# A change to a kernel

A Trainium2 kernel in raw Bass. Each change is traced through the code before it is run; then its result is given, and at the end why.

## The inputs

From the reference program:

~~~python
kernel_name = 'mk_adaln_attn_ffn_d1_seqx_r8_79da38'
~~~

The reference program's inputs, by name, type and shape:

~~~text
x: float32 [8, 128, 512]
itok_Bx16_0_63: int32 [8, 16]
itok_B_207_1644: int32 [8]
itok_B_1_14: int32 [8]
L0_cond_Wq: float32 [4096, 512]
L0_cond_Wk: float32 [1024, 512]
L0_cond_Wv: float32 [1024, 512]
L0_cond_Wo: float32 [512, 4096]
L0_cond_q_norm_w: float32 [128]
L0_cond_k_norm_w: float32 [128]
L0_cond_k_cache: float32 [64, 32, 8, 128]
L0_cond_v_cache: float32 [64, 32, 8, 128]
L0_attn_w_gate: float32 [1376, 512]
L0_attn_w_up: float32 [1376, 512]
L0_attn_w_down: float32 [512, 1376]
L0_cond2_weight: float32 [16, 512, 512]
L0_ffn_packed_w: int32 [131072]
L0_ffn_packed_b: int32 [256]
L0_ffn_scale_w: float32 []
L0_ffn_scale_b: float32 []
~~~

## The kernel

This version passes the check below. Parts that the changes do not touch are left out, as marked.

~~~python
import math
from contextlib import ExitStack
import concourse.bass as bass
from concourse import mybir
F32 = mybir.dt.float32
F32R = mybir.dt.float32r
BF16 = mybir.dt.bfloat16
I32 = mybir.dt.int32
U32 = mybir.dt.uint32
U16 = mybir.dt.uint16
ALU = mybir.AluOpType
ACT = mybir.ActivationFunctionType
P = 128
B, S, DM = 8, 128, 512
D, HQ, HK = 128, 32, 8
# ... lines 16 to 25 left out
STEPS = HK * B
# ... lines 27 to 29 left out
FI = 1376
DROP = FI // 2
FCH = [(i * P, min(P, FI - i * P)) for i in range((FI + P - 1) // P)]
# ... lines 33 to 37 left out
W_PIECES = [(slice(0, 2), slice(0, GQ)), (slice(2, NK), slice(0, GQ)), (slice(0, NK), slice(GQ, GW))]
WO_HALVES = [slice(0, REP // 2), slice(REP // 2, REP)]
ALL_BANKS = range(len(BANKS3))
LAST_BANK = len(BANKS3) - 1
# ... lines 42 to 46 left out
STEP_SIZES = (650.0, 900.0, 1200.0)
# ... lines 48 to 50 left out
ALL_ADDED = STEPS
TAIL = STEPS - 3
WG_FREE = (STEPS - 6, STEPS - 4, STEPS - 3, STEPS - 2)
FIRST = 3
# ... lines 55 to 65 left out
def wait(eng, sem, n):
    if n > 0:
        eng.wait_ge(sem, n)
def at_most(n):
    return min(n, STEPS)
def aligned(at):
    return -(-at // 32) * 32
def product3(pe, out, left, right, start, stop):
    pe.matmul(out, left[0], right[0], start=start, stop=False)
    pe.matmul(out, left[0], right[1], start=False, stop=False)
    return pe.matmul(out, left[1], right[0], start=False, stop=stop)
def adaln_attn_ffn(nc, xt, xn, lens, pages, ids, wqkv, wo, qw, kw, kc, vc, wg, wu, wd, wa, pw, pb, scales,
                   consts, out):
    with ExitStack() as whole:
        def semaphore(name):
            return whole.enter_context(nc.semaphore(name))
# ... lines 82 to 88 stand in the diff
        pages_in = semaphore("pages_in")
# ... lines 90 to 102 left out
        wo_lo_done = [semaphore(f"wo_lo_done{n}") for n in range(2)]
# ... lines 104 to 110 stand in the diff
        mask_done = semaphore("mask_done")
# ... lines 112 to 148 left out
        acc_added = semaphore("acc_added")
# ... lines 150 to 152 left out
        with ExitStack() as phase1:
            sb = tensors(phase1)
            ps = lambda name, n: phase1.enter_context(nc.psum_tensor(name, [P, n], F32))
# ... lines 156 to 224 left out
        wd_in = semaphore("wd_in")
        wa_in = semaphore("wa_in")
        xn_in = semaphore("xn_in")
        out_done = semaphore("out_done")
        wu_hi_done = semaphore("wu_hi_done")
# ... lines 230 to 236 stand in the diff
        upped = semaphore("upped")
        silu_done = semaphore("silu_done")
# ... lines 239 to 252 stand in the diff
        x1_turned = semaphore("x1_turned")
# ... lines 254 to 265 left out
        res_done = semaphore("res_done")
# ... lines 267 to 270 left out
        with ExitStack() as phase2:
            sb = tensors(phase2)
            ps = lambda name, n: phase2.enter_context(nc.psum_tensor(name, [P, n], F32))
            gu_ps = [ps(f"gu_ps{j}", 1536) for j in (1, 0)][::-1]
            turn2_ps, out_ps = ps("turn2_ps", 512), ps("out_ps", 512)
            NF = len(FCH)
            def placed(at):
                def place(name, shape, dt=F32, size=4):
                    here = nc.alloc_sbuf_tensor_at(name, [P, *shape], dt, offset=at[0])
                    at[0] = aligned(at[0] + math.prod(shape) * size)
                    return here
                return place
            def twice(at, name, shape):
                return [nc.alloc_sbuf_tensor_at(name + kind, [P, *shape], dt, offset=at)
                        for kind, dt in (("_raw", F32), ("_lo", F32R))]
            big = NK * FI * 4
            wg_raw, wg_lo = twice(weights_at, "wg", [NK, FI])
            wg_hi = nc.alloc_sbuf_tensor_at("wg_hi", [P, NK, FI], F32R, offset=weights_at + big)
            wu_raw, wu_lo = twice(weights_at + 2 * big, "wu", [NK, FI])
# ... lines 290 to 319 stand in the diff
            assert rest[0] <= small_at
            small = placed([phase1_end])
            scl = small("scl", [2])
            ids_sb = small("ids_sb", [B], I32)[0:1, :]
            sum_m = [small(f"sum_m{j}", [1]) for j in range(2)]
# ... lines 325 to 337 stand in the diff
            was = with_last(wa_sb, "wa", [NK, DM])
            assert last_at[0] <= weights_at + 2 * big
            turn_pss = [turn2_ps[:, :], gu_ps[0][:, 0:512]]
            out_pss = [out_ps[:, :], gu_ps[0][:, 512:1024]]
            HALVES = [slice(0, DM // 2), slice(DM // 2, DM)]
            down_last_ps = [gu_ps[0][:, 512:512 + DM // 2], gu_ps[1][:, 0:DM // 2]]
            turn_last_ps = [gu_ps[0][:, 0:DM // 2], gu_ps[1][:, 512:512 + DM // 2]]
            adapted_last_ps = [gu_ps[0][:, 1024:1024 + DM // 2], gu_ps[1][:, 1024:1024 + DM // 2]]
            def own(i):
# ... lines 347 to 355 stand in the diff
                def _(sp):
# ... lines 357 to 361 left out
                    for n, (ks, cols) in enumerate(W_PIECES):
                        sp.dma_start(w_raw[:, ks, cols], wqkv[0, :, ks, cols]).then_inc(w0_in[n], 16)
                    sp.dma_start(qkw[:, 0, :], qw).then_inc(table_in, 16)
                    sp.dma_start(qkw[:, 1, :], kw).then_inc(table_in, 16)
                    sp.dma_start(x_raw[:, 1:FIRST, :, :], xt_b[:, 1:FIRST, :, :]).then_inc(x_in[1], 16)
# ... lines 367 to 383 left out
                    sp.wait_ge(kv_projected, STEPS - B + 1)
                    sp.dma_start(wg_raw[:, 2:NK, :], wg[:, 2:NK, :]).then_inc(wg_in[1], 16)
                    sp.wait_ge(kv_projected, STEPS)
                    sp.dma_start(wu_raw[:, :, :], wu).then_inc(wu_in, 16)
# ... lines 388 to 398 stand in the diff
                        t = own(b)
# ... lines 400 to 405 left out
                        if not t:
                            wait(sp, res_done, b)
# ... lines 408 to 414 stand in the diff
                @block.gpsimd
                def _(pool):
# ... lines 417 to 421 left out
                    pool.tensor_scalar(idx[:, 0, :], pages_i[:, :], float(PSIZE * HK), cst[:, C_LANE:C_LANE + 1],
                                       ALU.mult, ALU.add).then_inc(idx_ready, 1)
# ... lines 424 to 453 left out
                    def norms(s, b):
                        wait(pool, squares_done, s + 1)
                        pool.tensor_tensor(ss_eps[:, :], ss[:, :], eps[:, :], ALU.add).then_inc(eps_added, 1)
# ... lines 457 to 460 left out
                    def step(s, b, g):
# ... lines 462 to 464 left out
                        if live(s + 3):
# ... lines 466 to 482 stand in the diff
# ... lines 483 to 486 left out
                        pool.tensor_tensor(x1s[t][:, :], x1s[t][:, :], xns[t][:, :], ALU.add).then_inc(x1_done, 1)
                    def add_bias(i):
                        t = own(i)
                        wait(pool, x1_done, i + 1)
                        pool.tensor_tensor(xns[t][:, :], x1s[t][:, :], bias[:, :], ALU.add).then_inc(x1b_done, 1)
# ... lines 492 to 496 left out
                    def add_int4(i):
# ... lines 498 to 512 stand in the diff
# ... lines 513 to 520 left out
                    def signed_weights():
                        lo, hi = slice(0, D // 2), slice(D // 2, D)
# ... lines 523 to 528 left out
                    def table(n, group, part):
# ... lines 530 to 533 left out
                        to = ((qa, qb), (ka, kb))[n][part]
# ... lines 535 to 554 left out
# ... lines 555 to 561 stand in the diff
                    last_tile(B - 1)
                @block.tensor
                def _(pe):
# ... lines 565 to 634 left out
                    def values(s, b, j):
                        if j == 0:
                            wait(pe, v_lo_done, s + 1)
                            if s == 0:
                                wait(pe, kv_copied, FIRST)
                        wait(pe, p_lo_done[j], s + 1)
                        at = (b + j) % 2
# ... lines 642 to 645 left out
                    def project_o(s, b, g):
# ... lines 647 to 653 stand in the diff
                            at = slice(h * P, (h + 1) * P)
                            last = product3(pe, proj_ps[:, :], (ot_hi[:, at], ot_lo[:, at]),
# ... lines 656 to 662 left out
                    def step(s, b, g):
# ... lines 664 to 731 left out
                    def front(i):
# ... lines 733 to 739 stand in the diff
                            last = pe.transpose(front_ps[i][:, k * P:(k + 1) * P], acc[:, i, k * P:(k + 1) * P], ident)
                        last.then_inc(c_turned, 1)
                    def products(j, w, bank, ks):
                        at, n = BANKS3[bank]
# ... lines 744 to 748 left out
                    def gate(i, bank, ks=range(NK)):
                        first, end = (1, 0) if i == 1 else (0, LAST_BANK)
# ... lines 751 to 772 left out
                    def turn_h(i, n):
# ... lines 774 to 813 stand in the diff
# ... lines 814 to 857 left out
                    def turn_y(i):
# ... lines 859 to 865 stand in the diff
# ... lines 866 to 874 left out
                    def second_tile(i):
# ... lines 876 to 878 left out
# ... lines 879 to 885 stand in the diff
# ... lines 886 to 970 left out
                def _(act):
# ... lines 972 to 1120 left out
                    def steps_ahead():
# ... lines 1122 to 1154 left out
                        split_x(4)
# ... lines 1156 to 1173 stand in the diff
                        wait(act, h_turned[n], i + 1)
# ... lines 1175 to 1185 stand in the diff
                        wait(act, downed, i + 1)
                        if i == 0:
                            act.wait_ge(unpacked, UNPACKED)
                        act.activation(x1s[t][:, :], out_pss[t], ACT.Copy).then_inc(down_copied, 1)
                    def copy_x1(i):
# ... lines 1191 to 1193 left out
                        act.activation(x1s[t][:, :], turn_pss[t], ACT.Copy).then_inc(x1_copied, 1)
                    def copy_y(i):
# ... lines 1196 to 1202 stand in the diff
                        wait(act, y_turned, i + 1)
                        act.activation(ys[t][:, :], turn_pss[t], ACT.Copy).then_inc(yt_copied, 1)
                        wait(act, yt_copied, i + 1)
                        act.activation(yt_his[t][:, :], ys[t][:, :], ACT.Copy).then_inc(yt_hi_done, 1)
                    def scale_int4(i):
                        t = own(i)
# ... lines 1209 to 1226 stand in the diff
                        act.activation(ys[1][:, at], adapted_last_ps[half], ACT.Copy).then_inc(y_copied, 1)
                    def round_y_last(half):
                        wait(act, y_turned, B + half)
                        at = HALVES[half]
                        act.activation(yt_his[1][:, at], turn_last_ps[half], ACT.Copy).then_inc(yt_hi_done, 1)
# ... lines 1232 to 1248 left out
                    act.activation(warm[:, :], eps[:, 0:1], ACT.Sin)
# ... lines 1250 to 1255 stand in the diff
                    for i in range(1, B - 1):
# ... lines 1257 to 1259 left out
                def _(dve):
# ... lines 1261 to 1265 left out
                    def split_w(g, n):
                        ks, cols = W_PIECES[n]
                        wait(dve, w_hi_done[n], g + 1)
                        dve.tensor_tensor(w_lo[:, ks, cols], w_raw[:, ks, cols], w_hi[:, ks, cols].bitcast(F32),
                                          ALU.subtract).then_inc(w_lo_done[n], 1)
# ... lines 1271 to 1277 left out
                    lo, hi = slice(0, D // 2), slice(D // 2, D)
# ... lines 1279 to 1285 stand in the diff
                        wait(dve, ropeq_done, s)
# ... lines 1287 to 1292 left out
                    def add_q(s, b):
                        wait(dve, ropeq_parts, s + 1)
                        dve.tensor_tensor(rot_q[:, b % 2, :, :], rot_q[:, b % 2, :, :], rot_b[:, 0:REP, :], ALU.add)\
                            .then_inc(ropeq_done, 1)
# ... lines 1297 to 1303 stand in the diff
                        wait(dve, kv_copied, s + 1)
# ... lines 1305 to 1357 left out
                    def split_probs(s, b, j):
                        wait(dve, p_hi_done[j], s + 1)
                        at = (b + j) % 2
# ... lines 1361 to 1366 left out
                    def add_up(s, b):
# ... lines 1368 to 1374 left out
                        added.then_inc(acc_added, 1)
                    def tables(n, group):
# ... lines 1377 to 1382 left out
                        dve.scalar_tensor_tensor(ta[:, bs, lo], cosines[:, bs, :], factor, w_of(lo), ALU.mult, ALU.mult)
# ... lines 1384 to 1390 stand in the diff
                                          ALU.subtract).then_inc(xt_lo_done, 1)
# ... lines 1392 to 1419 left out
                    def step(s, b):
# ... lines 1421 to 1426 left out
                        normalise(s + 1, b1, (1,))
# ... lines 1428 to 1433 stand in the diff
                        split_new_k(s + 2)
# ... lines 1435 to 1440 stand in the diff
                            add_q(s + 3, b3)
# ... lines 1442 to 1516 left out
                    def first_late_step(s, b):
# ... lines 1518 to 1528 left out
                        dve.memset(many[:, :], 0.0).then_inc(cleared, 1)
# ... lines 1530 to 1532 left out
                    def second_late_step(s, b):
# ... lines 1534 to 1538 left out
                        pick_guess(0, 2)
# ... lines 1540 to 1545 stand in the diff
                    def split_gate(s, slot):
                        piece = WG_LO_AT.get(s, (None, None))[slot]
                        if piece is not None:
                            k, half = piece // 2, piece % 2
                            at = slice(half * (FI // 2), (half + 1) * (FI // 2))
# ... lines 1551 to 1561 left out
                    def then(instruction):
                        picks[0] += 1
                        instruction.then_inc(picked, 1)
# ... lines 1565 to 1599 stand in the diff
                        after()
                        then(dve.match_replace(w[:, :], top[:, 0:8], w[:, :], -1.0))
# ... lines 1602 to 1606 left out
                        after()
# ... lines 1608 to 1618 stand in the diff
                        dve.wait_ge(upped, i + 1)
# ... lines 1620 to 1626 stand in the diff
# ... lines 1627 to 1629 left out
# ... lines 1630 to 1646 stand in the diff
                                after()
                                then(dve.tensor_tensor(found[:, :], found[:, :], taken[:, :], ALU.bitwise_or))
                                if bit:
                                    after()
# ... lines 1651 to 1657 stand in the diff
                            after()
                            then(dve.tensor_tensor_scan(rank, equal, equal, 0.0, ALU.add, ALU.bypass))
                            after()
                            then(dve.scalar_tensor_tensor(equal, rank, room[:, :], equal, ALU.is_gt, ALU.mult))
# ... lines 1662 to 1668 stand in the diff
                        dve.wait_ge(xn_last_in, 16)
                        wait(dve, downed, B + half)
                        dve.tensor_tensor(x1s[1][:, at], down_last_ps[half], xns[1][:, at], ALU.add)\
                            .then_inc(x1_last_done, 1)
                    def copy_x1_last(half):
                        wait(dve, x1_turned, B + half)
                        dve.tensor_copy(x1t_last[:, HALVES[half]], turn_last_ps[half]).then_inc(x1_last_copied, 1)
                    def split_y_last(half):
                        at = HALVES[half]
# ... lines 1678 to 1724 left out
                    for s in range(TAIL + 1):
# ... lines 1726 to 1732 left out
                        else:
                            step(s, b)
# ... lines 1735 to 1747 stand in the diff
# ... lines 1748 to 1752 left out
def kernel(x, itok_Bx16_0_63, itok_B_207_1644, itok_B_1_14, L0_cond_Wq, L0_cond_Wk, L0_cond_Wv, L0_cond_Wo,
# ... lines 1754 to 1769 left out
    arrays = dict(
# ... lines 1771 to 1783 left out
        wd=np.asarray(L0_attn_w_down).T,
# ... lines 1785 to 1797 left out
~~~

## The check

Each version is built for the chip and then run in the instruction-level simulator with its race detector on. The run must end, and the outputs must be finite and agree with the reference within bounds. A version can fail by a data race, a semaphore race, a deadlock, NaN or inf, wrong values, a read of memory that it has not written, or a refusal by the build. The simulator fills memory that was never written with NaN and refuses most reads of bytes that still belong to an earlier tile.

## Change 1, to the kernel above

~~~diff
--- before.py
+++ after.py
@@ -82,7 +82,9 @@
         def tensors(stack):
             return lambda name, shape, dt=F32: stack.enter_context(nc.sbuf_tensor(name, shape, dt))
         sb = tensors(whole)
+        acc_at = aligned(nc.sbuf_base)
         acc = sb("acc", [P, B, DM])
+        assert nc.sbuf_base == acc_at + B * DM * 4
         cst = sb("cst", [P, C_KEY])
         ident = cst[:, C_ID:C_ID + P]
         const_in = semaphore("const_in")
@@ -104,7 +106,7 @@
         setup_dve = semaphore("setup_dve")
         setup_pool = semaphore("setup_pool")
         sines_done = semaphore("sines_done")
-        tables_done = [semaphore(f"tables_done{n}") for n in range(2)]
+        tables_done = semaphore("tables_done")
         pool_tables_done = [semaphore(f"pool_tables_done{n}") for n in range(2)]
         filled = semaphore("filled")
         signed_done = semaphore("signed_done")
@@ -230,7 +232,6 @@
         wu_lo_done = semaphore("wu_lo_done")
         unpacked = semaphore("unpacked")
         c_turned = semaphore("c_turned")
-        ct_copied = semaphore("ct_copied")
         ct_hi_done = semaphore("ct_hi_done")
         ct_lo_done = semaphore("ct_lo_done")
         gated = semaphore("gated")
@@ -239,14 +240,16 @@
         abs_done = semaphore("abs_done")
         picked = semaphore("picked")
         cleared = semaphore("cleared")
-        flag_done = semaphore("flag_done")
-        flag_turned = semaphore("flag_turned")
         flag_ready = semaphore("flag_ready")
         held_dve = semaphore("held_dve")
         su_done = semaphore("su_done")
         h_done = semaphore("h_done")
         h_turned = [semaphore(f"h_turned{n}") for n in range(3)]
         h_copied = [semaphore(f"h_copied{n}") for n in range(3)]
+        h_lo_done = semaphore("h_lo_done")
+        wd_end_in = semaphore("wd_end_in")
+        wd_hi_done = semaphore("wd_hi_done")
+        wd_lo_done = semaphore("wd_lo_done")
         downed = semaphore("downed")
         down_copied = semaphore("down_copied")
         x1_done = semaphore("x1_done")
@@ -290,30 +293,35 @@
             wu_hi = nc.alloc_sbuf_tensor_at("wu_hi", [P, NK, FI], F32R, offset=weights_at + 3 * big)
             rest = [rest_at]
             place = placed(rest)
-            c_sb = place("c_sb", [DM])
             ct_hi, ct_lo = [None, None], [None, None]
             for j in range(2):
                 ct_hi[j] = place(f"ct_hi{j}", [DM], F32R)
                 ct_lo[j] = place(f"ct_lo{j}", [DM], F32R)
             s_sb0 = place("s_sb0", [FI])
-            m_sb0 = place("m_sb0", [FI])
-            junk = place("junk", [FI], BF16, 2)
-            h_sb0 = place("h_sb0", [FI])
+            m_sb = place("m_sb", [FI])
+            w_sb = place("w_sb", [FI])
+            junk = w_sb[:, FI // 2:FI].bitcast(BF16)
+            wd_raw, wd_lo = twice(rest[0], "wd", [NF - 1, DM])
+            rest[0] += (NF - 1) * DM * 4
+            packed_at = rest[0]
+            y = place("y", [DM])
+            x1 = place("x1", [DM])
+            ht_at = rest[0]
+            ht_raw = place("ht_raw", [NF, S])
+            ht_hi = nc.alloc_sbuf_tensor_at("ht_hi", [P, NF, S], F32R, offset=ht_at)
             wf_i = nc.alloc_sbuf_tensor_at("wf_i", [P, 2, 2, DM], I32, offset=rest[0])
             wf = place("wf", [2, 2, DM], F32R)
             bias_i = nc.alloc_sbuf_tensor_at("bias_i", [P, DM // 2, 2], I32, offset=rest[0])
             bias = place("bias", [DM])
-            ht_at = rest[0]
-            ht = place("ht", [NF, S])
-            y = place("y", [DM])
-            x1 = place("x1", [DM])
-            m_sb = [m_sb0, place("m_sb1", [FI])]
+            ht_lo = place("ht_lo", [NF, S], F32R)
             s_sb = [s_sb0, place("s_sb1", [FI])]
             xn_sb = place("xn_sb", [DM])
             wa_sb = place("wa_sb", [NK, DM])
             yt_hi, yt_lo = place("yt_hi", [DM], F32R), place("yt_lo", [DM], F32R)
-            wd_sb = place("wd_sb", [NF, DM])
-            h_sb = [h_sb0, place("h_sb1", [FI])]
+            wd_end_raw, wd_end_lo = twice(rest[0], "wd_end", [1, DM])
+            rest[0] += DM * 4
+            wd_hi_own = place("wd_hi_own", [6, DM], F32R)
+            wd_hi_acc = nc.alloc_sbuf_tensor_at("wd_hi_acc", [P, 5, DM], F32R, offset=acc_at)
             tried, found, taken = (place(n, [1], I32) for n in ("tried", "found", "taken"))
             top, chosen, many_turned = place("top", [TOP]), place("chosen", [TOP]), place("many_turned", [32])
             any_many = place("any_many", [1], I32)
@@ -325,13 +333,21 @@
             edge, count, slope, room, reach = (small(n, [1]) for n in ("edge", "count", "slope", "room", "reach"))
             many = small("many", [32])
             warm = small("warm", [1])
+            WD_PARTS = [slice(4, 8), slice(8, NF - 1), slice(0, 4)]
+            def wd_places(c):
+                if c == NF - 1:
+                    return wd_end_raw[:, 0, :], wd_hi_acc[:, 4, :], wd_end_lo[:, 0, :]
+                return wd_raw[:, c, :], wd_hi_acc[:, c, :] if c < 4 else wd_hi_own[:, c - 4, :], wd_lo[:, c, :]
+            def split_down(i, c):
+                return i >= (1 if c < 4 else 2 if c == NF - 1 else 0)
             HT_JOBS = [FCH[0:4], FCH[4:8], FCH[8:]]
             ALL_JOBS = range(len(HT_JOBS))
             last_at = [weights_at]
             place_last = placed(last_at)
             def with_last(t, name, shape, dt=F32):
                 return [t, place_last(name + "_last", shape, dt)]
-            hts = with_last(ht, "ht", [NF, S])
+            ht_his = with_last(ht_hi, "ht_hi", [NF, S], F32R)
+            ht_los = with_last(ht_lo, "ht_lo", [NF, S], F32R)
             xns, x1s, ys = (with_last(t, n, [DM]) for t, n in ((xn_sb, "xn"), (x1, "x1"), (y, "y")))
             x1t_last = place_last("x1t_last", [DM])
             yt_his, yt_los = (with_last(t, n, [DM], F32R) for t, n in ((yt_hi, "yt_hi"), (yt_lo, "yt_lo")))
@@ -347,9 +363,8 @@
                 return int(i == B - 1)
             def h_ps(i, n):
                 return (out_pss if n == 1 else turn_pss)[own(i)]
-            packed_at = ht_at + NF * S * 4
             pw_sb = nc.alloc_sbuf_tensor_at("pw_sb", [P, 2, DM], I32, offset=packed_at)[:, :, :]
-            pb_sb = ht[:, 0:2, :].rearrange("p c t -> p (c t)").bitcast(I32)
+            pb_sb = ht_raw[:, 0:2, :].rearrange("p c t -> p (c t)").bitcast(I32)
             front_ps = [proj_ps] * 2 + [turn2_ps] * (B - 2)
             with nc.Block() as block:
                 @block.sync
@@ -388,11 +403,11 @@
                     sp.wait_ge(p_turned[NJ - 1], STEPS - 1)
                     sp.dma_start(pw_sb, pw).then_inc(packed_in, 16)
                     sp.dma_start(pb_sb, pb).then_inc(packed_in, 16)
+                    sp.dma_start(wd_raw[:, :, :],
+                                 wd[0:(NF - 1) * P, :].rearrange("(c p) n -> p c n", p=P)).then_inc(wd_in, 16)
                     last = FCH[-1][1]
                     sp.wait_ge(acc_added, ALL_ADDED)
-                    sp.dma_start(wd_sb[:, 0:NF - 1, :],
-                                 wd[0:(NF - 1) * P, :].rearrange("(c p) n -> p c n", p=P)).then_inc(wd_in, 16)
-                    sp.dma_start(wd_sb[0:last, NF - 1, :], wd[(NF - 1) * P:FI, :]).then_inc(wd_in, 16)
+                    sp.dma_start(wd_end_raw[0:last, 0, :], wd[(NF - 1) * P:FI, :]).then_inc(wd_end_in, 16)
                     sp.wait_ge(scales_in, 2 * 16)
                     for b in range(B):
                         adapter = sp.value_load(ids_sb[:, b:b + 1], min_val=0, max_val=wa.shape[0] - 1)
@@ -408,7 +423,7 @@
                         sp.dma_start(xns[t][:, :], xn[b * S:(b + 1) * S, :]).then_inc(xn_last_in if t else xn_in, 16)
                         if b:
                             sp.wait_ge(res_done, b)
-                            sp.dma_start(out[(b - 1) * S:b * S, :], acc[:, b - 1, :]).then_inc(out_done, 16)
+                            sp.dma_start(out[(b - 1) * S:b * S, :], y[:, :]).then_inc(out_done, 16)
                     sp.wait_ge(res_last_done, 1)
                     sp.dma_start(out[(B - 1) * S:B * S, :], acc[:, B - 1, :]).then_inc(out_done, 16)
                     sp.wait_ge(out_done, B * 16)
@@ -466,17 +481,10 @@
                             gather_k(s + 3, b3, g + (b + 3) // B)
                         if s < 4:
                             table(s // 2, 2, s % 2)
-                        if s == STEPS - 3:
-                            for i in range(2):
-                                front(i)
                         if live(s + 1):
                             split_v(s + 1, b1)
                         if live(s + 3):
                             norms(s + 3, b3)
-                    def front(i):
-                        wait(pool, ct_hi_done, i + 1)
-                        pool.tensor_tensor(ct_lo[i % 2][:, :], c_sb[:, :], ct_hi[i % 2][:, :].bitcast(F32), ALU.subtract)\
-                            .then_inc(ct_lo_done, 1)
                     def add_x(i):
                         t = own(i)
                         wait(pool, down_copied, i + 1)
@@ -498,15 +506,13 @@
                         t = own(i)
                         wait(pool, int4_scaled, i + 1)
                         wait(pool, x1b_done, i + 1)
-                        pool.tensor_tensor(acc[:, i, :], ys[t][:, :], xns[t][:, :], ALU.add).then_inc(res_done, 1)
+                        pool.tensor_tensor(ys[t][:, :], ys[t][:, :], xns[t][:, :], ALU.add).then_inc(res_done, 1)
                     def tile(i):
                         if i > 1:
                             y_lo(i - 2)
                             add_int4(i - 2)
                         add_x(i - 1)
                         add_bias(i - 1)
-                        if i + 2 < B:
-                            front(i + 2)
                     def add_bias_last():
                         wait(pool, x1_last_done, len(HALVES))
                         pool.tensor_tensor(xns[1][:, :], x1s[1][:, :], bias[:, :], ALU.add).then_inc(x1b_done, 1)
@@ -555,7 +561,6 @@
                     for s in range(STEPS):
                         step(s, s % B, s // B)
                     pool.drain()
-                    front(2)
                     pool.wait_ge(unpacked, UNPACKED)
                     for i in range(1, B - 1):
                         tile(i)
@@ -647,7 +652,7 @@
                         wait(pe, kv_copied, at_most(s + 4))
                         wait(pe, o_lo_done, s + 1)
                         if s == TAIL:
-                            wait(pe, ct_copied, 2)
+                            wait(pe, ct_lo_done, 2)
                         for h in range(REP):
                             if b == 0 and h % 2 == 0:
                                 wait(pe, wo_lo_done[h // 2], g + 1)
@@ -733,7 +738,7 @@
                         if i < 2:
                             wait(pe, kv_copied, STEPS)
                             wait(pe, acc_added, TAIL)
-                            wait(pe, ct_copied, i)
+                            wait(pe, ct_lo_done, i)
                         elif i == 2:
                             wait(pe, max_done[REP - 1], STEPS)
                         for k in range(NK):
@@ -774,40 +779,50 @@
                         if n == 0:
                             wait(pe, h_done, i + 1)
                             if i == 0:
-                                wait(pe, ct_copied, 3)
+                                wait(pe, ct_lo_done, 3)
                             elif not own(i):
                                 wait(pe, yt_copied, i)
                         elif n == 1:
                             if not own(i):
                                 wait(pe, int4_scaled, i)
                         else:
-                            wait(pe, h_copied[0], i + 1)
+                            h_ready(i, 0)
                         to = h_ps(i, n)
                         for m, (at, width) in enumerate(HT_JOBS[n]):
-                            last = pe.transpose(to[0:width, m * P:(m + 1) * P], h_sb[i % 2][:, at:at + width], ident)
+                            last = pe.transpose(to[0:width, m * P:(m + 1) * P], s_sb[i % 2][:, at:at + width], ident)
                         last.then_inc(h_turned[n], 1)
+                    def h_ready(i, n):
+                        if n == 0:
+                            wait(pe, h_copied[0], 1)
+                        wait(pe, h_lo_done, 3 * i + n)
+                        if n == 2 and not split_down(i, NF - 1):
+                            wait(pe, h_copied[2], i + 1)
+                    def down_products(i, to, cols):
+                        t = own(i)
+                        for c in range(NF):
+                            width, first, end = FCH[c][1], c == 0, c == NF - 1
+                            raw, hi, lo = (w[0:width, cols] for w in wd_places(c))
+                            if c == 0:
+                                h_ready(i, 0)
+                                h_ready(i, 1)
+                            elif c == 8:
+                                h_ready(i, 2)
+                            if i == 0 and c in (4, 8):
+                                pe.wait_ge(wd_lo_done, 1 if c == 4 else 2)
+                            elif i == 1 and first:
+                                pe.wait_ge(wd_lo_done, 3)
+                            elif i == 2 and end:
+                                pe.wait_ge(wd_lo_done, 4)
+                            if split_down(i, c):
+                                last = product3(pe, to, (ht_his[t][0:width, c, :], ht_los[t][0:width, c, :]), (hi, lo),
+                                                first, end)
+                            else:
+                                last = pe.matmul(to, ht_raw[0:width, c, :], raw, start=first, stop=end)
+                        last.then_inc(downed, 1)
                     def down(i):
-                        for c in range(NF):
-                            width = FCH[c][1]
-                            if c == 0:
-                                wait(pe, h_copied[0], i + 1)
-                                wait(pe, h_copied[1], i + 1)
-                            elif c == 8:
-                                wait(pe, h_copied[2], i + 1)
-                            last = pe.matmul(out_ps[:, :], ht[0:width, c, :], wd_sb[0:width, c, :],
-                                             start=(c == 0), stop=(c == NF - 1))
-                        last.then_inc(downed, 1)
+                        down_products(i, out_ps[:, :], slice(0, DM))
                     def down_last(half):
-                        for c in range(NF):
-                            width = FCH[c][1]
-                            if c == 0:
-                                wait(pe, h_copied[0], B)
-                                wait(pe, h_copied[1], B)
-                            elif c == 8:
-                                wait(pe, h_copied[2], B)
-                            last = pe.matmul(down_last_ps[half], hts[1][0:width, c, :],
-                                             wd_sb[0:width, c, HALVES[half]], start=(c == 0), stop=(c == NF - 1))
-                        last.then_inc(downed, 1)
+                        down_products(B - 1, down_last_ps[half], HALVES[half])
                     def turn_x1_last(half):
                         wait(pe, x1_last_done, half + 1)
                         for r in range(2):
@@ -859,7 +874,7 @@
                         t = own(i)
                         wait(pe, y_copied, i + 1)
                         if i + 3 < B:
-                            wait(pe, ct_copied, i + 4)
+                            wait(pe, ct_lo_done, i + 4)
                         split = ys[t][:, :].rearrange("p (a q r) -> p a r q", a=2, r=2)
                         for c in range(NK):
                             last = pe.transpose(turn_pss[t][:, c * P:(c + 1) * P], split[:, c // 2, c % 2, :], ident)
@@ -879,7 +894,8 @@
                         up(i, 2)
                         for n in ALL_JOBS:
                             turn_h(i - 1, n)
-                        pe.wait_ge(wd_in, 2 * 16)
+                        pe.wait_ge(wd_in, 16)
+                        pe.wait_ge(wd_end_in, 16)
                         down(i - 1)
                         gate(i + 1, 1)
                         turn_x1(i - 1)
@@ -1156,18 +1172,31 @@
                         hide_keys(3)
                     def front(i):
                         wait(act, c_turned, i + 1)
-                        wait(act, ct_lo_done, i)
-                        act.activation(c_sb[:, :], front_ps[i][:, :], ACT.Copy).then_inc(ct_copied, 1)
-                        wait(act, ct_copied, i + 1)
-                        act.activation(ct_hi[i % 2][:, :], c_sb[:, :], ACT.Copy).then_inc(ct_hi_done, 1)
+                        act.activation(ct_hi[i % 2][:, :], front_ps[i][:, :], ACT.Copy).then_inc(ct_hi_done, 1)
                     def silu(i):
                         wait(act, gated, i + 1)
-                        wait(act, h_done, i - 1)
+                        wait(act, h_turned[2], i - 1)
                         act.activation(s_sb[i % 2][:, :], gu_ps[i % 2][:, 0:FI], ACT.Silu).then_inc(silu_done, 1)
                     def magnitudes(i):
                         wait(act, silu_done, i + 1)
-                        act.activation(m_sb[i % 2][:, :], s_sb[i % 2][:, :], ACT.Abs, accum_out=sum_m[i % 2][:, :])\
+                        wait(act, h_done, i)
+                        act.activation(m_sb[:, :], s_sb[i % 2][:, :], ACT.Abs, accum_out=sum_m[i % 2][:, :])\
                             .then_inc(abs_done, 1)
+                    def split_wd(n):
+                        act.wait_ge(wd_in, 16)
+                        act.wait_ge(acc_added, ALL_ADDED)
+                        at = WD_PARTS[n]
+                        if n == 2:
+                            act.wait_ge(c_turned, 4)
+                            to = wd_hi_acc[:, 0:4, :]
+                        else:
+                            to = wd_hi_own[:, at.start - 4:at.stop - 4, :]
+                        act.activation(to, wd_raw[:, at, :], ACT.Copy).then_inc(wd_hi_done, 1)
+                    def split_wd_end():
+                        raw, hi, _ = (w[0:FCH[-1][1], :] for w in wd_places(NF - 1))
+                        act.wait_ge(wd_end_in, 16)
+                        act.wait_ge(c_turned, 5)
+                        act.activation(hi, raw, ACT.Copy).then_inc(wd_hi_done, 1)
                     def copy_h(i, n):
                         t = own(i)
                         job, c, to = HT_JOBS[n], 4 * n, h_ps(i, n)
@@ -1175,11 +1204,14 @@
                         if i == 0:
                             act.wait_ge(unpacked, BIAS_READ)
                         full = sum(width == P for _, width in job)
-                        last = act.activation(hts[t][:, c:c + full, :].rearrange("p c t -> p (c t)"),
+                        into = ht_his[t] if split_down(i, c) else ht_raw
+                        last = act.activation(into[:, c:c + full, :].rearrange("p c t -> p (c t)"),
                                               to[:, 0:full * P], ACT.Copy)
-                        for m in range(full, len(job)):
-                            width = job[m][1]
-                            last = act.activation(hts[t][0:width, c + m, :], to[0:width, m * P:(m + 1) * P], ACT.Copy)
+                        if full < len(job):
+                            width = job[full][1]
+                            into = ht_his[t] if split_down(i, c + full) else ht_raw
+                            last = act.activation(into[0:width, c + full, :], to[0:width, full * P:(full + 1) * P],
+                                                  ACT.Copy)
                         last.then_inc(h_copied[n], 1)
                     def copy_down(i):
                         t = own(i)
@@ -1196,7 +1228,7 @@
                         t = own(i)
                         wait(act, adapted, i + 1)
                         if not t:
-                            wait(act, res_done, i)
+                            wait(act, out_done, i * 16)
                         act.activation(ys[t][:, :], out_pss[t], ACT.Copy).then_inc(y_copied, 1)
                     def split_y(i):
                         t = own(i)
@@ -1209,18 +1241,27 @@
                         wait(act, int4_done, i + 1)
                         act.activation(ys[t][:, :], out_pss[t], ACT.Copy, scale=scl[:, 0:1]).then_inc(int4_scaled, 1)
                     def tile(i):
+                        if i > 2:
+                            split_y(i - 2)
                         if i > 1:
-                            split_y(i - 2)
+                            if i == 2:
+                                split_wd(2)
+                            if i == 3:
+                                split_wd_end()
                             scale_int4(i - 2)
                         for n in ALL_JOBS:
                             copy_h(i - 1, n)
                         copy_down(i - 1)
                         copy_x1(i - 1)
                         silu(i + 1)
-                        magnitudes(i + 1)
+                        if i > 1:
+                            magnitudes(i + 1)
                         copy_y(i - 1)
                         if i + 2 < B:
                             front(i + 2)
+                        if i == 1:
+                            split_y(0)
+                            magnitudes(2)
                     def copy_y_last(half):
                         wait(act, adapted, B + half)
                         at = HALVES[half]
@@ -1250,6 +1291,8 @@
                     steps_ahead()
                     for s in range(STEPS):
                         step(s, s % B, s // B)
+                    split_wd(1)
+                    split_wd(0)
                     silu(1)
                     magnitudes(1)
                     act.wait_ge(scales_in, 2 * 16)
@@ -1279,7 +1322,7 @@
                     def rotate_q(s, b):
                         if s < B:
                             if s < 2 * FIRST:
-                                dve.wait_ge(tables_done[0], s // FIRST + 1)
+                                dve.wait_ge(tables_done, 1 if s < FIRST else 3)
                             else:
                                 dve.wait_ge(pool_tables_done[0], 2)
                         wait(dve, q_copied, s + 1)
@@ -1297,7 +1340,7 @@
                     def rotate_k(s, b):
                         if s < B:
                             if s < FIRST:
-                                dve.wait_ge(tables_done[1], 1)
+                                dve.wait_ge(tables_done, 2)
                             else:
                                 dve.wait_ge(pool_tables_done[1], s // FIRST * 2)
                         wait(dve, kn_turned, s)
@@ -1384,7 +1427,7 @@
                         dve.scalar_tensor_tensor(ta[:, bs, hi], cosines[:, bs, :], factor, w_of(hi), ALU.mult, ALU.mult)
                         dve.scalar_tensor_tensor(tb[:, bs, lo], sines[:, bs, :], -factor, w_of(hi), ALU.mult, ALU.mult)
                         dve.scalar_tensor_tensor(tb[:, bs, hi], sines[:, bs, :], factor, w_of(lo), ALU.mult, ALU.mult)\
-                            .then_inc(tables_done[n], 1)
+                            .then_inc(tables_done, 1)
                     def split_x(b):
                         dve.wait_ge(xt_hi_done, b + 1)
                         dve.tensor_tensor(xt_lo[:, b, :, :], x_raw[:, b, :, :], xt_hi[:, b, :, :].bitcast(F32),
@@ -1428,6 +1471,8 @@
                         split_probs(s, b, 4)
                         normalise(s + 1, b1, (2,))
                         split_gate(s, 0)
+                        if s == TAIL:
+                            split_c(0)
                         split_cached_k(s + 2)
                         normalise(s + 1, b1, (3,))
                         split_q(s + 2)
@@ -1435,6 +1480,8 @@
                         if live(s + 3):
                             rotate_q(s + 3, b3)
                         split_o(s)
+                        if s == TAIL:
+                            split_c(1)
                         maxima(s + 2, b2, (0, 1))
                         split_probs(s + 1, b1, 0)
                         if live(s + 3):
@@ -1540,6 +1587,7 @@
                         split_probs(s, b, 4)
                         unpack(0)
                         split_o(s)
+                        split_c(2)
                         times_up(0)
                         pick_near(0)
                         add_up(s, b)
@@ -1565,35 +1613,84 @@
                     def after():
                         if picks[0]:
                             dve.wait_ge(picked, picks[0])
-                    def below(m, threshold):
-                        return dve.tensor_scalar(junk[:, :], m[:, :], threshold, None, ALU.is_lt, ALU.add,
+                    def below(threshold):
+                        return dve.tensor_scalar(junk, m_sb[:, :], threshold, None, ALU.is_lt, ALU.add,
                                                  accum_out=count[:, :])
+                    def split_c(i):
+                        wait(dve, ct_hi_done, i + 1)
+                        dve.tensor_tensor(ct_lo[i % 2][:, :], front_ps[i][:, :], ct_hi[i % 2][:, :].bitcast(F32),
+                                          ALU.subtract).then_inc(ct_lo_done, 1)
+                    def split_h(i, n):
+                        t = own(i)
+                        job, c, to = HT_JOBS[n], 4 * n, h_ps(i, n)
+                        dve.wait_ge(h_copied[n], i + 1)
+                        full = sum(width == P for _, width in job)
+                        last = dve.tensor_tensor(ht_los[t][:, c:c + full, :].rearrange("p c t -> p (c t)"),
+                                                 to[:, 0:full * P],
+                                                 ht_his[t][:, c:c + full, :].rearrange("p c t -> p (c t)").bitcast(F32),
+                                                 ALU.subtract)
+                        if full < len(job) and split_down(i, c + full):
+                            width = job[full][1]
+                            last = dve.tensor_tensor(ht_los[t][0:width, c + full, :],
+                                                     to[0:width, full * P:(full + 1) * P],
+                                                     ht_his[t][0:width, c + full, :].bitcast(F32), ALU.subtract)
+                        last.then_inc(h_lo_done, 1)
+                    def split_wd(n):
+                        at = WD_PARTS[n]
+                        dve.wait_ge(wd_hi_done, (2, 1, 3)[n])
+                        if n == 2:
+                            dve.wait_ge(downed, 1)
+                            hi = wd_hi_acc[:, 0:4, :]
+                        else:
+                            hi = wd_hi_own[:, at.start - 4:at.stop - 4, :]
+                        dve.tensor_tensor(wd_lo[:, at, :], wd_raw[:, at, :], hi.bitcast(F32), ALU.subtract)\
+                            .then_inc(wd_lo_done, 1)
+                    def split_wd_end():
+                        raw, hi, lo = (w[0:FCH[-1][1], :] for w in wd_places(NF - 1))
+                        dve.wait_ge(wd_hi_done, 4)
+                        dve.wait_ge(downed, 2)
+                        dve.tensor_tensor(lo, raw, hi.bitcast(F32), ALU.subtract).then_inc(wd_lo_done, 1)
                     def pick(i):
-                        for guess in range(len(STEP_SIZES)):
-                            pick_guess(i, guess)
+                        pick_guess(i, 0)
+                        if i >= 2 and i + 1 < B:
+                            split_c(i + 1)
+                        pick_guess(i, 1)
+                        pick_guess(i, 2)
+                        if i == 2:
+                            split_h(1, 0)
+                            split_wd(2)
+                            split_h(1, 1)
+                            split_h(1, 2)
+                        if i == 3:
+                            split_wd_end()
                         pick_near(i)
+                        if i > 2:
+                            split_h(i - 1, 0)
                         pick_edge(i)
+                        if i > 2:
+                            split_h(i - 1, 1)
+                            split_h(i - 1, 2)
                     def pick_guess(i, guess):
-                        m, step = m_sb[i % 2], STEP_SIZES[guess]
+                        step = STEP_SIZES[guess]
                         if guess == 0:
                             dve.wait_ge(abs_done, i + 1)
-                            wait(dve, h_turned[2], i - 1)
                             wait(dve, h_done, i)
                             after()
                             then(dve.tensor_scalar(edge[:, :], sum_m[i % 2][:, :], MEDIAN_OF_MEAN / FI, None, ALU.mult))
                         after()
                         then(dve.tensor_scalar(slope[:, :], edge[:, :], -1.0 / step, None, ALU.mult))
-                        then(below(m, edge[:, :]))
+                        then(below(edge[:, :]))
                         after()
                         then(dve.scalar_tensor_tensor(edge[:, :], count[:, :], -(step + DROP + AIM), slope[:, :],
                                                       ALU.add, ALU.mult))
                     def pick_near(i):
-                        m, w = m_sb[i % 2], h_sb[i % 2]
                         after()
-                        then(below(m, edge[:, :]))
-                        then(dve.scalar_tensor_tensor(w[:, :], m[:, :], edge[:, :], m[:, :], ALU.is_lt, ALU.mult))
+                        then(below(edge[:, :]))
+                        after()
+                        then(dve.scalar_tensor_tensor(w_sb[:, :], m_sb[:, :], edge[:, :], m_sb[:, :],
+                                                      ALU.is_lt, ALU.mult))
                     def pick_edge(i):
-                        w = h_sb[i % 2]
+                        w = w_sb
                         after()
                         then(dve.tensor_scalar(room[:, :], count[:, :], 0.5 - DROP, None, ALU.add))
                         then(dve.max(top[:, 0:8], w[:, :]))
@@ -1608,11 +1705,11 @@
                         then(dve.tensor_scalar(chosen[:, 0:TOP - 1], top[:, 0:TOP - 1], edge[:, :], None,
                                                ALU.is_gt, ALU.add, accum_out=reach[:, :]))
                         after()
-                        dve.scalar_tensor_tensor(many[:, 0:1], reach[:, :], 0.5, room[:, :],
-                                                 ALU.add, ALU.not_equal).then_inc(flag_done, 1)
-                        dve.wait_ge(flag_done, i + 1)
-                        dve.transpose(many_turned[:, :], many[:, :]).then_inc(flag_turned, 1)
-                        dve.wait_ge(flag_turned, i + 1)
+                        then(dve.scalar_tensor_tensor(many[:, 0:1], reach[:, :], 0.5, room[:, :],
+                                                      ALU.add, ALU.not_equal))
+                        after()
+                        then(dve.transpose(many_turned[:, :], many[:, :]))
+                        after()
                         dve.tensor_reduce(any_many[:, :], many_turned[:, :], mybir.AxisListType.X, ALU.max)\
                             .then_inc(flag_ready, 1)
                     def times_up(i):
@@ -1620,7 +1717,7 @@
                         dve.tensor_tensor(s_sb[i % 2][:, :], gu_ps[i % 2][:, 0:FI], s_sb[i % 2][:, :], ALU.mult)\
                             .then_inc(su_done, 1)
                     def drop_lower_half(i):
-                        m, su, h = m_sb[i % 2], s_sb[i % 2], h_sb[i % 2]
+                        m, su = m_sb, s_sb[i % 2]
                         dve.wait_ge(flag_ready, i + 1)
                         dve.sem_inc(held_dve, 1)
                         blocks = [dve.value_load(any_many[q:q + 1, 0:1], min_val=0, max_val=1)
@@ -1630,17 +1727,17 @@
                         start = picks[0]
                         with dve.If(blocks[0] + blocks[1] + blocks[2] + blocks[3] < 1):
                             dve.sem_inc(picked, GENERAL_LINKS)
-                            dve.scalar_tensor_tensor(h[:, :], m[:, :], edge[:, :], su[:, :], ALU.is_gt, ALU.mult)\
+                            dve.scalar_tensor_tensor(su[:, :], m[:, :], edge[:, :], su[:, :], ALU.is_gt, ALU.mult)\
                                 .then_inc(h_done, 1)
                         with dve.Else():
-                            equal, rank, kept = (h[:, 0:FI // 2].bitcast(BF16), h[:, FI // 2:FI].bitcast(U16),
-                                                 junk[:, :])
+                            equal, rank, kept = (w_sb[:, 0:FI // 2].bitcast(BF16), w_sb[:, FI // 2:FI].bitcast(U16),
+                                                 junk)
                             found_f = found[:, :].bitcast(F32)
                             dve.memset(found[:, :], 0)
                             then(dve.memset(tried[:, :], 1 << 30))
                             for bit in range(30, -1, -1):
                                 after()
-                                then(below(m, tried[:, :].bitcast(F32)))
+                                then(below(tried[:, :].bitcast(F32)))
                                 after()
                                 then(dve.tensor_scalar(taken[:, :], count[:, :], DROP - 0.5, 2.0 ** bit,
                                                        ALU.is_lt, ALU.mult))
@@ -1651,7 +1748,7 @@
                                     then(dve.tensor_scalar(tried[:, :], found[:, :], 1 << (bit - 1), None,
                                                            ALU.bitwise_or))
                             after()
-                            then(below(m, found_f))
+                            then(below(found_f))
                             after()
                             then(dve.tensor_scalar(room[:, :], count[:, :], -1.0, float(DROP), ALU.mult, ALU.add))
                             then(dve.tensor_scalar(equal, m[:, :], found_f, None, ALU.is_equal))
@@ -1662,7 +1759,7 @@
                             after()
                             then(dve.scalar_tensor_tensor(kept, m[:, :], found_f, equal, ALU.is_gt, ALU.max))
                             after()
-                            dve.tensor_tensor(h[:, :], kept, su[:, :], ALU.mult).then_inc(h_done, 1)
+                            dve.tensor_tensor(su[:, :], kept, su[:, :], ALU.mult).then_inc(h_done, 1)
                         assert picks[0] == start + GENERAL_LINKS
                     def add_x_last(half):
                         at = HALVES[half]
@@ -1735,13 +1832,21 @@
                     first_late_step(TAIL + 1, B - 2)
                     second_late_step(TAIL + 2, B - 1)
                     pick_edge(0)
+                    split_wd(1)
                     drop_lower_half(0)
+                    split_wd(0)
+                    split_h(0, 1)
+                    split_h(0, 2)
                     unpack(1)
                     unpack_bias()
                     for i in range(1, B):
                         pick(i)
                         times_up(i)
+                        if i == 1:
+                            split_c(3)
                         drop_lower_half(i)
+                    for n in ALL_JOBS:
+                        split_h(B - 1, n)
                     for half in range(2):
                         add_x_last(half)
                         copy_x1_last(half)
~~~

### Trace

Step 1. Inventory, in the diff's order.
- `acc_at` records the base of `acc` (8 * 512 * 4 = 16384 bytes).
- `tables_done` becomes one semaphore.
- `ct_copied`, `flag_done` and `flag_turned` go. `h_lo_done`, `wd_end_in`, `wd_hi_done` and `wd_lo_done` arrive.
- Layout: `c_sb`, `m_sb1` and the two `h_sb` go. `w_sb`, `wd_raw`/`wd_lo` (same bytes), `ht_raw`/`ht_hi` (same bytes), `ht_lo`, `wd_end`, `wd_hi_own` and `wd_hi_acc` (over `acc`) arrive.
- Helpers `wd_places` and `split_down`; last-tile copies of `ht_hi` and `ht_lo`; `packed_at` and `pb_sb` move.
- sync: `wd` is loaded earlier, its end chunk goes on `wd_end_in`, and output comes from `y`.
- gpsimd: `front` is removed; `add_int4` writes `ys`.
- tensor: waits move to `ct_lo_done`; `turn_h` reads `s_sb`; `down_products` is new.
- scalar: `front`, `silu`, `magnitudes`, `split_wd`, `copy_h` and the order within `tile` change.
- vector: `split_c`, `split_h`, `split_wd`, a reordered `pick`, flags on `picked`, and h written into `s_sb`.

Step 2. `tables_done`: q waits 1 for s < 3 and 3 for s = 3..5; k waits 2. This fits the vector order q0, k0, q1. The calls are left out. All increments come from one engine.

Step 3. Layout in bytes from `rest_at`: ct buffers 8192, `s_sb0`, `m_sb` and `w_sb` 5504 each, giving 24704. `wd_raw` ends at 45184, where `packed_at` now lies (45376 before). `pw_sb` covers 4096 bytes, exactly `y` and `x1`. `ht_raw` runs 49280 to 54912. `wf` follows to 63104 and `bias` to 65152. Which phase 1 buffers lie under these is left out.

Step 4. Does `wd_hi_acc` overwrite live `acc` rows? Chunks 0 to 3 cover rows 0 to 3 and are written after `act.wait_ge(c_turned, 4)`. Chunk index 4 covers row 4 and is written after `c_turned` 5. The transposes of those rows are then complete. Output no longer uses rows 0 to 6, and row 7 is untouched.

Step 5. Does tensor use chunks 4 to 7 too early? Vector issues `split_wd(1)` (chunks 8, 9) first, so `wd_lo_done` 1 does not cover chunks 4 to 7, yet `down(0)` at c = 4 waits only for 1. Before c = 0, however, `h_ready(0, 1)` waits `h_lo_done` 1, which comes from `split_h(0, 1)`, issued on vector after `split_wd(0)`. VectorE is strict FIFO according to the Trainium skill's TensorE page, and `split_h(0, 1)` is a later datapath instruction with its own completion increment. The number is misleading, but the other wait covers the chunks.

Step 6. `h_lo_done` values: tile 0 gives 1 and 2 (jobs 1, 2); tile 1 gives 3, 4, 5; tile 2 gives 6, 7, 8. `h_ready` asks for more than the value before its own job: job 0 of tile 1 needs 3, job 1 needs 4, job 2 needs 5. Its form is `3 * i + n`, giving exactly 3, 4, 5. For tile 0 it gives 0, 1, 2, and job 0 there uses `h_copied[0]` 1. The counts agree.

Step 7. In-place `wd_lo`: `down(0)` reads raw chunks 0 to 3, and vector waits `downed` 1 before overwriting them. The end chunk is raw for tiles 0 and 1, and vector waits `downed` 2. `down(1)` waits `wd_lo_done` 3 and `down(2)` waits 4. `wd_hi_done` is 1, 2, 3, 4 in scalar order, and `(2, 1, 3)[n]` matches it.

Step 8. `split_c`, traced call by call. Vector runs `split_c(0)` and `split_c(1)` in step TAIL, and `split_c(2)` in the second late step. The final loop adds `if i == 1: split_c(3)`. `pick(i)` holds `if i >= 2 and i + 1 < B: split_c(i + 1)`. For i = 2 this is `split_c(3)` again; i = 3 gives 4, and i = 6 gives 7. So the sequence is 0, 1, 2, 3, 3, 4, 5, 6, 7: nine increments for eight tiles.

Step 9. Is the second `split_c(3)` harmless? It waits `ct_hi_done` 4, already met, then reads `front_ps[3]`, which is `turn2_ps`, and writes `ct_lo[1]`. What does `turn2_ps` hold by then? `pick_guess(2, 0)` came before it and waited `abs_done` 3, from `magnitudes(2)`. In scalar `tile(1)` that follows `split_y(0)`, which waits for `y_turned` 1. So `turn_y(0)` has already written all four blocks of `turn_pss[0]`, the same `turn2_ps`. The data of front 3 is gone on every schedule, and `ct_lo[1]` is replaced by a transposed y minus `ct_hi[1]`.

Step 10. Is that read ordered against tensor and scalar? In tensor's tile 2, `turn_h(1, 0)` writes `turn2_ps` after only `h_done` 2 and `yt_copied` 1. `h_done` 2 comes from `drop_lower_half(1)`, before `pick(2)`; `yt_copied` 1 comes from `split_y(0)`. Neither names the duplicate read. Vector, between `abs_done` 3 and that read, waits for nothing in tensor's tile 2. So the transpose write and the vector read of one bank are unordered. Scalar's `copy_h(1, 0)` reads the same bank after `h_turned[0]` 2, also unordered with it. The Trainium skill's PSUM page states that two engines in one bank and quadrant at once collide, reads included.

Step 11. Further consequence: `turn_y(1)` waits `ct_lo_done` 5, meant for `split_c(4)`. The duplicate now supplies 5, so `turn_y(1)` may overwrite front 4 in `turn2_ps` before it is consumed. Every later guard of this kind is one short too.

Step 12. Could a deadlock come first? `split_c(3)` in trip 1 needs scalar `front(3)`, which precedes `magnitudes(2)` in `tile(1)`, so it does not wait on `h_done` 2. `split_wd(2)` in `pick(2)` needs only `downed` 1 and scalar's early `tile(2)`. `split_wd_end` needs `downed` 2. `split_c(4)` in `pick(3)` needs scalar `front(4)`, after `copy_y(1)`, and none of these waits on a later vector action. Surplus increments block nothing.

Step 13. Output from `y`: `copy_y(i)` waits `out_done` i * 16 and the store waits `res_done`, so reuse is covered.

Step 14. Weighing: the duplicate `split_c(3)` spoils tile 3's low part on every schedule, and its PSUM read is unordered with the transpose of tile 1's h. The race detector should meet the unordered access before any outputs are compared. The forecast is a data race on `turn2_ps`, with wrong values as the fallback.

Verdict before the run: it fails with a data race (chance of passing: 4 in 100).

### Result

The version failed with a data race.

~~~text
PsumBankConflict: PSUM bank conflict (core 0): DVE READ(turn2_ps) and the earlier PE WRITE(turn2_ps) both use PSUM bank 6, partitions 0-31, and nothing orders them: the earlier instruction is PE instruction #6940 and engine DVE is only synchronized with PE instructions through #6916.
Prior Instruction I-11736 :  PE Matmult out=[dt.float32@turn2_ps_set+384:[[512, 128], [1, 128]]] in=[dt.float32@cst_set:[[210, 128], [1, 128]], dt.float32@s_sb1_74_set+384:[[1376, 128], [1, 128]]] start_tensor_calc=True stop_tensor_calc=True is_transpose=True tile_size=(128, 128) tile_position=(0, 0)  update:S[h_turned0]++1
Current Instruction I-20940 : DVE TensorTensor wait:S[ct_hi_done]>=4 out=[dt.float32r@ct_lo1_59_set:[[512, 128], [1, 512]]] in=[dt.float32@turn2_ps_set:[[512, 128], [1, 512]], dt.float32@ct_hi1_58_set:[[512, 128], [1, 512]]] op=AluOpType.subtract  update:S[ct_lo_done]++1
~~~

## Trying a fix

Steps 8 to 10 found this fault. DVE I-20940, waiting `ct_hi_done` >= 4, is the repeated `split_c(3)` in `pick(2)`. It reads `turn2_ps` after DVE is ordered only through PE #6916, while `turn_h(1, 0)` writes there as PE #6940 (I-11736).

~~~diff
--- before.py
+++ after.py
@@ -1653,5 +1653,5 @@
                     def pick(i):
                         pick_guess(i, 0)
-                        if i >= 2 and i + 1 < B:
+                        if i > 2 and i + 1 < B:
                             split_c(i + 1)
                         pick_guess(i, 1)
~~~

Trip 1 keeps `split_c(3)`, which `turn_y(0)` needs before `magnitudes(2)` can run; dropping that call instead would deadlock. `pick(3)` to `pick(6)` now supply 4 to 7, so `ct_lo_done` ends at eight and `turn_y(i)` again waits for the right split. `split_c(4)` needs `front(4)`, which waits for no later vector action. The risk is a second race in the later tiles, never reached so far, or in left-out lines. Chance of passing: 86 in 100.

The patched version passed the check.

The run confirms that the repeated `split_c(3)` was the fault and that no further one stops the simulator. It does not test the claim that dropping the other call would deadlock, though the printed waits support it, and the patched version was not run on a chip. The patch cures the fault: it removes the surplus read and increment, adds no wait, and gives up no part of the change.

## Why change 1 failed

Each front in PSUM may be read only between the transposes that make it and the next write to its bank, and the wait `ct_hi_done` 4, already met by the first `split_c(3)`, orders the repeated read after those transposes but not before or after the later writes to the bank. The rule comes from the message, and the Trainium skill's PSUM page agrees. Before the change scalar alone copied each front out of PSUM, once per tile, and `turn_y` waited for `ct_copied`.

A chip would be harmed too. The page says that such an overlap raises an error and mostly corrupts the read. Apart from timing, `ct_lo[1]` is overwritten from bank contents that are no longer front 3 before `gate(3, 1)`, which follows `down(1)`. Not run on a chip.

The trace in hindsight. The forecast was right, and steps 8 to 10 decided it. One clause is too narrow: step 9 says that `ct_lo[1]` gets a transposed y minus `ct_hi[1]`, but the message shows a transpose of tile 1's h coming before the read, so the bank may hold h instead; that front 3 is gone stays true. Steps 2 and 3 rested partly on left-out lines (the table calls, the phase 1 layout), and step 9 on the unprinted increment in `turn_y`. The patched version's pass closes, for the simulator, the doubts about reuse of `acc`, the split of `wd` and deadlock. The short `ct_lo_done` guards of step 11 went away with the duplicate that caused them.

To carry over. When a per-tile helper moves into a pipelined loop with some calls peeled out by hand, list every call index across the peeled calls and the loop's condition. A repeated index can read a reused PSUM bank, and it also shifts every later count on its semaphore.
